# A change to a kernel

A Trainium2 kernel in raw Bass. Each change is traced through the code before it is run; then its result is given, and at the end why.

## The inputs

From the reference program:

~~~python
kernel_name = 'mk_lm_tower_d1_tok_ids4096_r4_ade688'
~~~

The reference program's inputs, by name, type and shape:

~~~text
x: int32 [16, 512]
L0_tok_W: float32 [1024, 4100]
L0_tok_b: float32 [1024]
L0_attn_Win: float32 [128, 1024]
L0_attn_bin: float32 [128]
L0_attn_ln1_w: float32 [4, 128]
L0_attn_ln1_b: float32 [4, 128]
L0_attn_phz_re: float32 [4, 128]
L0_attn_phz_im: float32 [4, 128]
L0_attn_lc_re: float32 [4, 128]
L0_attn_lc_im: float32 [4, 128]
L0_attn_sc_lin: float32 [4, 128]
L0_attn_ln2_w: float32 [4, 128]
L0_attn_ln2_b: float32 [4, 128]
L0_attn_W1: float32 [4, 512, 128]
L0_attn_b1: float32 [4, 512]
L0_attn_W2: float32 [4, 128, 512]
L0_attn_b2: float32 [4, 128]
L0_attn_lnl_w: float32 [128]
L0_attn_lnl_b: float32 [128]
L0_attn_Wout: float32 [1024, 128]
L0_attn_bout: float32 [1024]
L0_ffn_W: float32 [1024, 1024]
L0_ffn_bias: float32 [1024]
L0_ffn_A: float32 [16, 16, 1024]
L0_ffn_Bf: float32 [16, 1024, 16]
L0_ffn_coeffs: float32 [16]
L0_ffn_scales: float32 [16]
~~~

## The kernel

This version passes the check below. Parts that the changes do not touch are left out, as marked.

~~~python
import concourse.bass as bass
from concourse import mybir
from contextlib import ExitStack
P = 128
ABSMAX = bass.bass_isa.ReduceOp.absmax
VOCAB, DIM, DFF, DEPTH = 1024, 128, 512, 4
NSEQ, SEQ = 16, 512
ORDER = 4
EXP = 16 * 16
TILES = NSEQ * SEQ // P
TPS = SEQ // P
STEPS = 2 * TPS
ROUNDS = NSEQ // 2
ROWS = ORDER * (VOCAB + 1)
HALF = ROWS // 2
WIDE = VOCAB + DIM
RING = 2 * STEPS
# ... lines 18 to 29 left out
GATHERS = [
# ... lines 31 to 35 left out
    [[(4, 1)], [(5, 0), (3, 3), (4, 2)]],
    [[(5, 1)], [(6, 0), (4, 3), (5, 2), (6, 1)]],
# ... lines 38 to 71 stand in the diff
    f32, f16, bf16, i32 = mybir.dt.float32, mybir.dt.float16, mybir.dt.bfloat16, mybir.dt.int32
    u32 = mybir.dt.uint32
    ALU, ACT, AX = mybir.AluOpType, mybir.ActivationFunctionType, mybir.AxisListType
    HV = VOCAB // 2
    VC = VOCAB // P
    FC = DFF // P
    KC = EXP // P
    ctx = ExitStack()
    with ctx:
# ... lines 81 to 84 left out
        def sem(name):
            return ctx.enter_context(nc.semaphore(name))
# ... lines 87 to 97 left out
        we = sb("we", [P, VC, 2, VOCAB], f16)
# ... lines 99 to 103 left out
        G = sb("G", [P, RING, WIDE])
# ... lines 105 to 111 left out
        fg = sb("fg", [P, FC, SEQ])
# ... lines 113 to 116 left out
        AR = sb("AR", [P, 3 * VOCAB])
        tokb_row = sb("tokb_row", [P, WIDE])
        h2 = [AR[:, 0:VOCAB], AR[:, VOCAB:2 * VOCAB]]
        ez = AR[:, 2 * VOCAB:3 * VOCAB]
        ezT = [sb("ezT0", [P, 2, VOCAB], f16), sb("ezT1", [P, 2, VOCAB], f16)]
        oh = sb("oh", [P, HV])
# ... lines 123 to 129 left out
        TC = pb("TC", [P, SEQ])
        TF = pb("TF", [P, SEQ])
# ... lines 132 to 151 stand in the diff
        wof = bias_row
        weff = we[:, :, :, :].rearrange("p v h o -> p (v h o)").bitcast(f32).rearrange("p (v o) -> p v o", v=VC)
        wsum = [FO, FW]
        def S(n, w=DEPTH):
# ... lines 156 to 163 left out
        dmax, dmaxp, wpart = S(92, 3), S(96, 3), S(100, 4)
        bmax = S(104, 1)
# ... lines 166 to 174 stand in the diff
        s_mT, s_md, s_mo, s_mx = (sem(n) for n in ("max_turned", "max_diagonal", "max_spread", "max_known"))
        s_cp = [sem("comb_products_out0"), sem("comb_products_out1")]
        s_const = sem("consts")
        s_idx2 = sem("idx_offset")
        s_dv = sem("dve_setup")
        s_lo_chain = sem("vector_setup_chain")
        s_pl = sem("pool_setup")
        s_turns = sem("late_cos_sin")
        s_rad = sem("radius")
        s_pmag = sem("magnitude")
        s_winc, s_winp, s_winT, s_bpp, s_bp = (sem(n) for n in (
            "win_centred", "win_transposed", "win_t_copied", "bp_product", "bp_done"))
        s_ptp, s_pte, s_ptt, s_ptr = (sem(n) for n in (
            "ptab_product", "ptab_evacuated", "ptab_turned", "ptab_rows"))
        s_ptd = [sem("ptab_out0"), sem("ptab_out1")]
        s_ptl = sem("ptab_out_last")
        s_b1m, s_bom, s_lom = sem("b1_product"), sem("bo_product"), sem("lora_product")
        s_lbs, s_lad, s_max = sem("lora_b_weighted"), sem("lora_added"), sem("wmax_part")
        s_hi, s_lo, s_whi, s_wlo = sem("w_hi"), sem("w_lo"), sem("dense_hi"), sem("dense_lo")
        s_fill = sem("g_filled")
# ... lines 195 to 201 stand in the diff
            "stats", "meanvar", "vareps", "rstd", "z", "zT", "x", "rot", "scan", "prod", "y", "yT", "h"))
        f_st, f_mv, f_ve, f_rs, f_z, f_zT, f_zh, f_zl, f_f1, f_g, f_f2, f_y, f_yT, f_h = (sem("ffn_" + n) for n in (
            "stats", "meanvar", "vareps", "rstd", "z", "zT", "zh", "zl", "f1", "g", "f2", "y", "yT", "h"))
        l_nm = sem("last_shift")
        l_st, l_mv, l_ve, l_rs, l_z, l_zT, l_zh, l_zl = (sem("last_" + n) for n in (
            "stats", "meanvar", "vareps", "rstd", "z", "zT", "zh", "zl"))
        e_wo, e_h2, e_st, e_mv, e_ve, e_rs, e_z, e_zh, e_zl, e_T, e_mm, e_out = (sem("end_" + n) for n in (
            "wo", "h2", "stats", "meanvar", "vareps", "rstd", "z", "zh", "zl", "turned", "mm", "out"))
        s_out = [sem("out_dma0"), sem("out_dma1")]
        s_out_b = sem("out_dma_second_half")
        def after(eng, s, v):
            if not (isinstance(v, int) and v <= 0):
                eng.wait_ge(s, v)
        def held(eng, v):
            return v if isinstance(v, int) else eng.to_reg(v)
        class Round:
# ... lines 218 to 225 left out
            def end_mm(self, k):
                return 0 <= STEPS * (self.n - 1) + k - 1 < TILES
            def end_late(self, k):
                return 0 <= STEPS * (self.n - 1) + k - 2 < TILES
            def tiles(self, plan):
                got = [(STEPS * (self.n + 1) + j, q) for j, q in plan]
                return [(t, q) for t, q in got if t < TILES]
            def gathers(self, k, part):
# ... lines 234 to 243 stand in the diff
                plan = (STATS_FIRST if self.n == 0 else STATS)[k]
                return [t for t in (STEPS * (self.n + 1) + j for j in plan) if t < TILES]
# ... lines 246 to 249 left out
            def at(self, table, k, part=None):
                got = table.get(k, ([], [], []) if part is not None else []) if self.first else []
                return got if part is None or not self.first else got[part]
# ... lines 253 to 259 left out
        def _(sp):
            tokv = tok_w.rearrange("(v p) j -> p v j", p=P)
            def block_in(b):
                for half in range(2):
                    if b >= 2:
                        sp.wait_ge(s_ptp, 2 * (b - 2) + half + 1)
                    sp.dma_start(wblk[b % 2][half], tokv[:, 4 * half:4 * half + 4, 512 * b:512 * b + 512]).then_inc(s_wblk[b % 2][half], 16)
            sp.dma_start(idx_sb[:, :, :], idx).then_inc(s_idx, 16)
            sp.dma_start(tokb_row[:, 0:VOCAB], tok_b.partition_broadcast(P)).then_inc(s_tb, 16)
            sp.dma_start(par[:, :], cols).then_inc(s_par, 16)
            sp.dma_start(win_sb, win).then_inc(s_win, 16)
            sp.dma_start(bin_row[:, :], bin_.partition_broadcast(P)).then_inc(s_rows, 16)
            sp.dma_start(w1f, w1t).then_inc(s_w1, 16)
# ... lines 273 to 301 stand in the diff
                    sp.dma_start(comb_lo[rows, 0:VOCAB], tok_wt[rows, :]).then_inc(s_cw[q], 16)
                else:
                    sp.dma_start(comb_hi[rows.start - HALF:rows.stop - HALF, 0:VOCAB], tok_wt[rows, :]).then_inc(s_cw[q], 16)
            for q, n in COPY_ORDER:
# ... lines 306 to 316 stand in the diff
            rounds(sp, body)
            sp.wait_ge(s_out[0], 16 * TILES // 2)
            sp.wait_ge(s_out[1], 16 * TILES // 2)
            sp.wait_ge(s_out_b, 16 * TILES)
            for b in range(2):
                sp.wait_ge(s_ptd[b], 64)
            sp.wait_ge(s_ptl, 16)
            sp.wait_ge(s_cp[0], 16 * 7)
            sp.wait_ge(s_cp[1], 16 * 4)
# ... lines 326 to 328 left out
        def _(pool):
# ... lines 330 to 332 left out
            nc.gpsimd.memset(tokb_row[:, VOCAB:WIDE], 0.0).then_inc(s_one, 1)
# ... lines 334 to 341 left out
            def tokens(t, q):
                if q == 0:
                    pool.wait_ge(s_fill, t + 1)
                after(pool, s_g[t % STEPS], 64 * (t // STEPS) + 16 * q)
                gather(G[:, t % RING, 0:VOCAB], tok_wt, idx_sb[:, t, q:q + 1], s_g[t % STEPS])
            def projected(t, q):
                last = ((q + 1) * (VOCAB + 1) - 1) // 512
                pool.wait_ge(s_ptd[0], 16 * min(last // 2 + 1, 4))
                pool.wait_ge(s_ptd[1], 16 * min((last + 1) // 2, 4))
                if last == 8:
# ... lines 352 to 358 stand in the diff
                    pool.wait_ge(s_fill, t + 1)
                for n in (0, 1) if q < 2 else (2, 3):
                    pool.wait_ge(s_cw[n], 64)
# ... lines 362 to 368 stand in the diff
                else:
                    gather(G[:, t % RING, :], comb_hi, idx_hi[:, t, q - 2:q - 1], s_g[t % STEPS])
# ... lines 371 to 375 left out
            def rstd(n, tiles, mvsem, vesem, rssem, v, at=0):
                q = slice(at, at + tiles)
                pool.wait_ge(mvsem, v + 1)
                nc.gpsimd.tensor_tensor(ve[n][:, q], mv[n][:, q, 1], eps_t[:, 0:tiles], ALU.add).then_inc(vesem, 1)
                pool.wait_ge(vesem, v + 1)
                nc.gpsimd.tensor_tensor(rs[n][:, q], ve[n][:, q], mhalf[:, 0:tiles], ALU.pow).then_inc(rssem, 1)
# ... lines 382 to 390 left out
            def body(r):
                p = r.p
                for k in range(STEPS):
# ... lines 394 to 401 stand in the diff
                                    projected(t, q)
                        for t, q in r.gathers(k, part):
                            if t < 2 * STEPS:
                                continue
                            if t < 3 * STEPS and q < 2:
                                tokens(t, q)
                                if part == T:
# ... lines 409 to 450 left out
        def _(act):
            def fill(slot):
                nc.scalar.activation(G[:, slot, :], tokb_row[:, :], ACT.Copy).then_inc(s_fill, 1)
            act.wait_ge(s_tb, 16)
            act.wait_ge(s_one, 1)
            for t in range(TPS):
                fill(t)
            act.wait_ge(s_winp, 1)
# ... lines 459 to 468 stand in the diff
            def high(dst, src, n):
                nc.scalar.activation(dst, src, ACT.Identity, scale=wsc[:, n:n + 1]).then_inc(s_hi, 1)
            def rows_copied(b):
                act.wait_ge(s_ptt, b + 1)
                if b >= 2:
                    act.wait_ge(s_ptd[b % 2], 16 * (b // 2))
                    act.wait_ge(s_cp[b % 2], 16 * (b // 2 + (2 if b in (6, 8) else 0)))
# ... lines 476 to 496 stand in the diff
                act.wait_ge(s_ptp, 2 * b + 2)
                if b >= 2:
                    act.wait_ge(s_ptt, b - 1)
                nc.scalar.activation(ptT[b % 2][:, 0:n], FO[:, HV * (b % 2):HV * (b % 2) + n], ACT.Identity, bias=bp4).then_inc(s_pte, 1)
                if b >= 1:
                    rows_copied(b - 1)
                if b == 8:
                    rows_copied(8)
            def weights_high():
                act.wait_ge(s_scaled, 1)
# ... lines 507 to 513 stand in the diff
                nc.scalar.activation(we[:, LORA_ORDER[i], 0, :], wsum[i % 2][:, :], ACT.Identity, scale=wsc[:, 0:1]).then_inc(s_whi, 1)
            def body(r):
                p = r.p
                for k in range(STEPS):
                    u, uf, tau, L, Lf = STEPS * p + k, STEPS * p + k - 1, STEPS * (p - 1) + k, k // 2, (k - 1) % STEPS // 2
                    def x_conv():
# ... lines 520 to 525 stand in the diff
                        weights_high()
                        table_block(0)
                        table_block(1)
                    if r.ffn(k):
                        act.wait_ge(f_zT, uf + 1)
                        after(act, f_f1, 4 * uf)
# ... lines 532 to 538 stand in the diff
                        after(act, l_zT, 2 * (p - 1) + k)
# ... lines 540 to 543 left out
                    def last_high():
# ... lines 545 to 547 left out
                        nc.scalar.activation(lzh[k][:, :], TC[:, :], ACT.Copy, scale=ZUP).then_inc(l_zh, 1)
                    if r.last(k) and not r.ffn_first(k):
                        last_high()
                    def refill():
                        if r.end(k) and tau + RING < TILES:
                            act.wait_ge(e_h2, tau + 1)
# ... lines 554 to 559 stand in the diff
                                last_high()
                            act.wait_ge(f_f1, 4 * uf + c + 1)
                            after(act, f_f2, uf)
                            nc.scalar.activation(fg[:, c, :], F1[c % 2][:, :], ACT.Silu, bias=b1p[:, FC * Lf + c:FC * Lf + c + 1],
                                                 scale=wds[:, 1:2]).then_inc(f_g, 1)
                    def end_high():
                        act.wait_ge(e_T, tau + 1)
                        after(act, e_mm, 2 * tau - 2)
                        nc.scalar.activation(ezT[k % 2][:, 0, :], FW[:, :], ACT.Copy, scale=ZUP).then_inc(e_zh, 1)
                    if r.end(k) and not (k == 0 or r.ffn_first(k)):
                        end_high()
                    if r.ffn(k):
                        act.wait_ge(f_f2, uf + 1)
                        after(act, f_yT, uf)
# ... lines 574 to 588 stand in the diff
        @block.tensor
        def _(pe):
# ... lines 591 to 597 left out
            turn(FO, win_sb, VC).then_inc(s_winp, 1)
            pe.wait_ge(s_winT, 1)
            pe.wait_ge(s_par, 16)
# ... lines 601 to 603 left out
            def bias_products():
                pe.wait_ge(s_w1, 16)
# ... lines 606 to 610 left out
                pe.wait_ge(s_wo, 16)
# ... lines 612 to 615 left out
            def turn_block(b):
# ... lines 617 to 619 left out
                else:
                    pe.wait_ge(s_ptr, b - 1)
                at = HV * (b % 2)
                if b < 8:
                    turn(FW[:, at:at + HV], ptT[b % 2], 4).then_inc(s_ptt, 1)
# ... lines 625 to 627 left out
            def table_half(i):
# ... lines 629 to 640 left out
                last.then_inc(s_ptp, 1)
# ... lines 642 to 645 left out
            def direct(s):
                pe.wait_ge(s_bp, 1)
# ... lines 648 to 656 stand in the diff
                        turn(F1[half], G[:, tile, HV * half:HV * half + HV], 4).then_inc(s_dT, 1)
                    for half in range(2):
                        n = 2 * tile + half
                        pe.wait_ge(s_dc, n + 1)
                        for v in range(4):
                            last = mm(TC[:, P * t:P * t + P], GT[half][:, P * v:P * v + P], winT[:, 4 * half + v, :],
                                      start=half == 0 and v == 0, stop=half == 1 and v == 3)
                        last.then_inc(s_dp, 1)
            def turn_max(src):
                nc.tensor.transpose(F1[0][0:3, 0:P], src, ident[:, :]).then_inc(s_mT, 1)
            def spread_max(n):
                pe.wait_ge(s_md, n)
                mm(F1[1][:, 0:3], lzn[0:3, 0:P], dg[0:3, 0:3], start=True, stop=True).then_inc(s_mo, 1)
            bias_products()
            direct(0)
            def split3(dst, wh, wl, ah, al, start, stop):
                mm(dst, wh, ah, start=start, stop=False)
                mm(dst, wl, ah, start=False, stop=False)
# ... lines 675 to 681 stand in the diff
                    pe.wait_ge(s_pte, 9)
                    pe.wait_ge(s_ptr, 9)
                else:
                    pe.wait_ge(s_wlo, i - 1)
                for n in range(2):
                    o = slice(n * HV, n * HV + HV)
# ... lines 688 to 691 left out
            def body(r):
                p = r.p
                for k in range(STEPS + 1 if r.n == ROUNDS else STEPS):
                    u, uf, tau, Lf = STEPS * p + k, STEPS * p + k - 1, STEPS * (p - 1) + k, (k - 1) % STEPS // 2
                    def project():
                        s, t = k // TPS, k % TPS
                        pe.wait_ge(l_zl, 2 * (p - 1) + s + 1)
                        if tau == 0:
                            pe.wait_ge(s_wlo, VC)
                        after(pe, e_zh, tau)
                        after(pe, e_zl, tau)
                        for n in range(2):
                            o = slice(n * HV, n * HV + HV)
# ... lines 705 to 707 left out
                        last.then_inc(e_wo, 1)
# ... lines 709 to 714 stand in the diff
                        after(pe, f_h, uf)
                        turn(TF, fz, TPS).then_inc(f_zT, 1)
                    def z_last():
# ... lines 718 to 723 left out
                        else:
                            pe.wait_ge(c_h, u)
                        turn(TC, lzn, TPS).then_inc(l_zT, 1)
                    def end_half(n, v0=0, v1=VC):
                        tp = tau - 1
                        o = slice(n * HV, n * HV + HV)
                        if v0 == 0:
                            if n == 0:
                                if r.n == 1 and k == 1:
                                    pe.wait_ge(s_wlo, VC)
# ... lines 734 to 779 left out
                    if r.first and k == 0:
                        pe.wait_ge(s_max, 2)
# ... lines 782 to 789 left out
                    def set_up(part):
                        for i in r.at(HALVES, k, part):
                            table_half(i)
                        for i in r.at(LORA, k, part):
# ... lines 794 to 799 stand in the diff
                        up(0)
# ... lines 801 to 820 left out
                    if r.layers:
# ... lines 822 to 824 left out
                        turn(TC, cy, TPS).then_inc(c_yT, 1)
                    if dense:
                        end_half(1, 0, 1)
                    if r.ffn(k) and not (r.first and k == 1):
                        pe.wait_ge(f_y, uf + 1)
                        turn(TF, fy, TPS).then_inc(f_yT, 1)
                    if r.ffn(k) and r.end(k) and k == 0:
                        if dense:
                            end_half(1, 1, 3)
                        z_end()
                        if dense:
# ... lines 836 to 846 stand in the diff
            V = nc.vector
            done = [0]
            def chain(ins):
                done[0] += 1
                ins.then_inc(s_lo_chain, 1)
                dve.wait_ge(s_lo_chain, done[0])
            dve.wait_ge(s_idx, 16)
# ... lines 854 to 857 left out
            dve.wait_ge(s_par, 16)
# ... lines 859 to 861 left out
            dve.wait_ge(s_win, 16)
# ... lines 863 to 886 left out
            def largest_known(n, dst):
                dve.wait_ge(s_mT, n)
                chain(V.tensor_reduce(dg[0:3, 3:4], F1[0][0:3, 0:P], AX.X, ALU.max))
                V.tensor_scalar(dg[0:3, 0:3], ident[0:3, 0:3], dg[0:3, 3:4], None, ALU.mult).then_inc(s_md, 1)
                dve.wait_ge(s_mo, n)
                chain(V.tensor_copy(dst, F1[1][:, 0:3]))
                V.nop().then_inc(s_mx, 1)
# ... lines 894 to 972 left out
            def tile_stats(t):
                dve.wait_ge(s_g[t % STEPS], 64 * (t // STEPS + 1))
                n = t % STEPS
                for q in range(2):
                    last = V.bn_stats(st["i"][:, n, 6 * q:6 * q + 6], G[:, t % RING, q * HV:q * HV + HV])
                last.then_inc(i_st, 1)
                dve.wait_ge(s_const, 2)
                dve.wait_ge(i_st, t + 1)
                V.bn_aggr(mv["i"][:, n, :], st["i"][:, n, :]).then_inc(i_mv, 1)
            for t in range(TPS):
                tile_stats(t)
            def body(r):
                p = r.p
                for k in range(r.steps()):
                    u, uf, tau, L, Lf = STEPS * p + k, STEPS * p + k - 1, STEPS * (p - 1) + k, k // 2, (k - 1) % STEPS // 2
# ... lines 988 to 1025 left out
                    if r.first and k == 1:
# ... lines 1027 to 1031 left out
                        for t in range(TPS, STEPS):
                            tile_stats(t)
                    if layers and k < 2:
                        v = 2 * p + k
                        if r.first:
                            dve.wait_ge(s_dp, STEPS * (k + 1))
# ... lines 1038 to 1047 stand in the diff
                            slot = TPS * k + t
                            at = (STEPS * p + slot) % RING
                            row = TC[:, P * t:P * t + P] if r.first else G[:, at, VOCAB:WIDE]
# ... lines 1051 to 1095 left out
                    def ones():
                        dve.wait_ge(s_lom, VC)
                        V.memset(ez[:, 0:1], 1.0).then_inc(s_dv, 1)
# ... lines 1099 to 1110 left out
                    def lora_sum(i):
                        v, acc = LORA_ORDER[i], wsum[i % 2][:, :]
                        dve.wait_ge(s_weff, 16 * VC // 2)
                        dve.wait_ge(s_lom, i + 1)
                        if v > 0:
                            V.tensor_tensor(acc, weff[:, v, :], acc, ALU.add).then_inc(s_lad, 1)
                        else:
                            chain(V.tensor_tensor(acc, weff[:, 0, :], acc, ALU.add))
                            V.scalar_tensor_tensor(out=acc, in0=bias_row, scalar=ident[:, 0:1], in1=acc,
                                                   op0=ALU.mult, op1=ALU.add).then_inc(s_lad, 1)
                    def lora_low(i):
                        v, acc = LORA_ORDER[i], wsum[i % 2][:, :]
# ... lines 1123 to 1146 stand in the diff
                        chain(V.scalar_tensor_tensor(out=t1[:, 0:1], in0=dmax[:, 0:1], scalar=2.0, in1=t1[:, 0:1], op0=ALU.mult, op1=ALU.add))
                        chain(V.tensor_tensor(wmax[:, 0:1], t1[:, 0:1], bmax, ALU.max))
                        scale(0)
                    def out_half():
                        tp = tau - 1
                        dve.wait_ge(e_mm, 2 * tp + 1)
                        hb = h2[(k - 1) % 2][:, 0:HV]
                        V.scalar_tensor_tensor(out=hb, in0=FO[:, 0:HV], scalar=wds[:, 0:1], in1=hb, op0=ALU.mult, op1=ALU.add).then_inc(e_out, 1)
                    def conv_sum():
# ... lines 1156 to 1162 stand in the diff
                            back()
                        low_halves(False, True)
                        if r.end_mm(k):
                            out_half()
                        for t in r.stats_at(k)[:-1]:
                            tile_stats(t)
# ... lines 1169 to 1179 left out
                    else:
                        if end:
                            end_sum()
                        if r.first and k in (2, 3):
                            doubled(SEQ // 2, cm2, sm2, k, k + 1)
                            V.nop().then_inc(s_turns, 1)
                        if r.first and k == 0:
                            weights_prepared()
                            largest_known(1, wmax)
# ... lines 1189 to 1200 stand in the diff
                        if end:
                            end_z()
                        if r.ffn_first(k):
# ... lines 1204 to 1210 stand in the diff
                        if r.end_mm(k):
                            out_half()
                        if layers:
                            conv_sum()
# ... lines 1215 to 1233 stand in the diff
           L0_attn_b1, L0_attn_W2, L0_attn_b2, L0_attn_lnl_w, L0_attn_lnl_b, L0_attn_Wout, L0_attn_bout, L0_ffn_W,
           L0_ffn_bias, L0_ffn_A, L0_ffn_Bf, L0_ffn_coeffs, L0_ffn_scales):
# ... lines 1236 to 1267 left out
    ptab = nc.dram_tensor("ptab", (ROWS, DIM), mybir.dt.float32, kind="Internal").ap()
    comb_lo = nc.dram_tensor("comb_lo", (HALF, WIDE), mybir.dt.float32, kind="Internal").ap()
    comb_hi = nc.dram_tensor("comb_hi", (HALF, WIDE), mybir.dt.float32, kind="Internal").ap()
# ... lines 1271 to 1273 left out
~~~

## The check

Each version is built for the chip and then run in the instruction-level simulator with its race detector on. The run must end, and the outputs must be finite and agree with the reference within bounds. A version can fail by a data race, a semaphore race, a deadlock, NaN or inf, wrong values, a read of memory that it has not written, or a refusal by the build. The simulator fills memory that was never written with NaN and refuses most reads of bytes that still belong to an earlier tile. The race detector takes semaphore waits and drains, with what follows from them, as order. Queue order serves between TensorE's matmuls and transposes, except in the row-tile case below; on another engine it does not order a compute instruction's write after an earlier compute instruction's read, whatever the distance. It also counts as data races, when nothing orders them, two engines on one PSUM bank and 32-partition quadrant, reads included; two matmuls from different row tiles of one tiling mode into one bank and quadrant; and two Pool instructions in which different Q7 cores both read or both write the same 16 partitions, the cores being counted from each operand's start partition. A wait on an engine's compute instruction covers its earlier compute instructions. Most reads of SBUF or PSUM bytes last written under another tensor's name are refused, padding included.

## Change 1, to the kernel above

~~~diff
--- before.py
+++ after.py
@@ -38,34 +38,24 @@
     [[(5, 3)], [(7, 0), (6, 2), (7, 1), (6, 3)]],
 ]
 EARLY_TOKENS = [
-    [[], [(0, 0), (1, 0)]],
-    [[(2, 0)], [(3, 0), (0, 1), (1, 1), (2, 1), (3, 1), (0, 2), (1, 2)]],
-    [[(2, 2)], [(3, 2), (0, 3), (1, 3), (2, 3), (3, 3)]],
-    [[(4, 0)], [(5, 0), (6, 0), (7, 0)]],
-    [[(4, 1)], [(5, 1), (6, 1), (7, 1)]],
-    [[(4, 2)], [(5, 2), (6, 2), (7, 2)]],
-    [[(4, 3)], [(5, 3), (6, 3), (7, 3)]],
-    [[], []],
-]
-EARLY_PROJECTED = [
     [[], []],
     [[], []],
-    [[], [(0, 0), (1, 0), (2, 0), (3, 0)]],
-    [[], [(0, 1), (1, 1), (2, 1), (3, 1)]],
-    [[], [(0, 2), (1, 2), (2, 2), (3, 2)]],
-    [[], [(0, 3), (1, 3), (2, 3), (3, 3)]],
-    [[], [(4, 0), (5, 0), (6, 0), (7, 0)]],
-    [[(4, 1)], [(5, 1), (6, 1), (7, 1), (4, 2), (5, 2), (6, 2), (7, 2)]],
+    [[(0, 0)], [(1, 0), (2, 0), (3, 0), (0, 1)]],
+    [[(1, 1)], [(2, 1), (3, 1), (0, 2), (1, 2)]],
+    [[(2, 2)], [(3, 2), (0, 3), (1, 3), (2, 3), (3, 3)]],
+    [[(4, 0)], [(5, 0), (6, 0), (7, 0), (4, 1), (5, 1)]],
+    [[(6, 1)], [(7, 1), (4, 2), (5, 2), (6, 2), (4, 3), (5, 3)]],
+    [[(7, 2)], [(6, 3), (7, 3)]],
 ]
-LATE_PROJECTED = [[(-4, 3)], [(-3, 3), (-2, 3), (-1, 3)]]
 STATS = [[-2, -1], [], [], [0], [1], [2], [3], [4, 5]]
-STATS_FIRST = [[], [], [], [0, 1], [2, 3], [], [], [4, 5]]
-HALVES = {0: ([0, 1], [], [2, 3]), 1: ([4, 5], [], [6, 7]), 2: ([8], [9], [10, 11]), 3: ([12], [13], [14, 15, 16, 17])}
-BLOCKS = {2: [4, 5], 3: [6, 7, 8]}
+STATS_FIRST = [[], [], [], [], [], [0, 1], [2, 3], [4, 5]]
+HALVES = {0: ([], [], [0, 1, 2, 3]), 1: ([4, 5], [], [6, 7]), 2: ([8], [], [9, 10, 11]), 3: ([12], [], [13, 14, 15]), 4: ([16], [], [17])}
+BLOCKS = {1: [2, 3], 2: [4, 5], 3: [6, 7], 4: [8]}
+DIRECT = {(0, 5): [8, 9], (0, 6): [10, 11], (1, 0): [12, 13, 14, 15]}
 COPY_ORDER = [(q, n) for q in (2, 3, 0, 1) for n in range(4)]
-LORA = {5: ([], [0], [1]), 6: ([], [2], [3]), 7: ([4, 5], [6], [7])}
-LORA_EARLY = {6: [0, 1], 7: [4, 5]}
-LORA_LATE = {6: [2, 3], 7: [6, 7]}
+LORA = {5: ([], [], [0, 1]), 6: ([], [2], [3, 4]), 7: ([], [5], [6, 7])}
+LORA_EARLY = {(0, 6): [0, 1], (0, 7): [3, 4], (1, 0): [6, 7]}
+LORA_MID = {6: [2], 7: [5]}
 LORA_ORDER = [1, 2, 3, 4, 5, 6, 7, 0]
 def program(nc, idx, tok_wt, tok_w, cols, tok_b, win, bin_, w1t, w2t, woutt, bout, ffn_wt, ffn_bias,
             lora_a, lora_bt, out, ptab, comb_lo, comb_hi):
@@ -132,20 +122,22 @@
         F1 = [pb("F1a", [P, SEQ]), pb("F1b", [P, SEQ])]
         FO = pb("FO", [P, VOCAB])
         FW = pb("FW", [P, VOCAB])
-        wblk = [[we[:, 4 * b + 2 * n:4 * b + 2 * n + 2, :, :].rearrange("p a b c -> p (a b c)").bitcast(f32).rearrange("p (v j) -> p v j", v=4)
-                 for n in range(2)] for b in range(2)]
+        spare = G[:, RING - TPS:RING, :].rearrange("p t c -> p (t c)")
+        wblk = [[we[:, 4 + 2 * n:6 + 2 * n, :, :].rearrange("p a b c -> p (a b c)").bitcast(f32).rearrange("p (v j) -> p v j", v=4)
+                 for n in range(2)],
+                [spare[:, 4 * HV * n:4 * HV * n + 4 * HV].rearrange("p (v j) -> p v j", v=4) for n in range(2)]]
         wtail = sb("wtail", [P, VC, ORDER])
         dg = sb("dg", [P, 4])
-        GT = [AR[:, HV * n:HV * n + HV] for n in range(2)]
+        GT = [fg[:, n, :] for n in range(2)]
         ptT = [AR[:, VOCAB + HV * n:VOCAB + HV * n + HV] for n in range(2)]
-        pt_rows = [AR[:, 2 * VOCAB + HV * n:2 * VOCAB + HV * n + HV].rearrange("p (t d) -> p t d", t=4) for n in range(2)]
+        pt_rows = [AR[:, HV * n:HV * n + HV].rearrange("p (t d) -> p t d", t=4) for n in range(2)]
         win_sb = conv[:, 4:6, :].rearrange("p a b -> p (a b)")
         winT = ezT[0][:, :, :].rearrange("p a b -> p (a b)").bitcast(f32).rearrange("p (v d) -> p v d", v=VC)
         w1f = w2[:, :, :, :].rearrange("p a b c -> p (a b c)")
         la = AR[:, 0:2 * VOCAB].rearrange("p (k i) -> p k i", k=KC)
         lb = [AR[:, 2 * VOCAB:3 * VOCAB], ezT[1][:, :, :].rearrange("p a b -> p (a b)").bitcast(f32)]
         tmp = [fg[:, 2 * n:2 * n + 2, :].rearrange("p a b -> p (a b)") for n in range(2)]
-        tmp_late = [lb[1][:, HV * n:HV * n + HV] for n in range(2)]
+        tmp_late = [lb[0][:, HV * n:HV * n + HV] for n in range(2)]
         nsel, mix = oh[:, 0:P], oh[:, P:2 * P]
         bout_row = ezT[1][:, :, :].rearrange("p a b -> p (a b)").bitcast(f32)
         bias_row = lz[:, :, :].rearrange("p a b -> p (a b)").bitcast(f32)
@@ -166,9 +158,9 @@
         cm2, sm2 = S(108), S(112)
         def pcol(name, n=0, w=1):
             return par[:, PCOLS[name][0] + n:PCOLS[name][0] + n + w]
-        s_par, s_idx, s_rows, s_win, s_w1, s_wo, s_w2, s_weff, s_lora, s_bo = (
+        s_par, s_idx, s_rows, s_win, s_w1, s_wo, s_w2, s_weff, s_lora, s_lb, s_bo = (
             sem(n) for n in ("par_in", "idx_in", "rows_in", "win_in", "w1_in", "wo_in", "w2_in",
-                             "ffnw_in", "lora_in", "bout_in"))
+                             "ffnw_in", "lora_in", "lora_b_in", "bout_in"))
         s_wblk = [[sem("wblk_in%d%d" % (b, n)) for n in range(2)] for b in range(2)]
         s_tb, s_bf, s_wt = sem("tok_b_in"), sem("ffn_bias_in"), sem("wblk_tail_in")
         s_cw = [sem("comb_rows_copied%d" % q) for q in range(ORDER)]
@@ -195,7 +187,7 @@
         s_scaled = sem("w_scale")
         s_g = [sem("gathered_sum%d" % n) for n in range(STEPS)]
         s_gp = [sem("gathered_projected%d" % n) for n in range(STEPS)]
-        s_dT, s_dc, s_dp = sem("direct_turned"), sem("direct_copied"), sem("direct_product")
+        s_dT, s_dc, s_dp, s_dg = sem("direct_turned"), sem("direct_copied"), sem("direct_product"), sem("direct_in_ring")
         s_one = sem("constant_rows")
         i_st, i_mv, i_ve, i_rs, i_h = (sem("in_" + n) for n in ("stats", "meanvar", "vareps", "rstd", "h"))
         c_st, c_mv, c_ve, c_rs, c_z, c_zT, c_x, c_rot, c_scan, c_prod, c_y, c_yT, c_h = (sem("conv_" + n) for n in (
@@ -234,10 +226,10 @@
                 return [] if self.n == 0 else self.tiles(GATHERS[k][part])
             def early_tokens(self, k, part):
                 return self.tiles(EARLY_TOKENS[k][part]) if self.n == 0 else []
-            def early_projected(self, k, part):
-                if self.n == 0:
-                    return self.tiles(EARLY_PROJECTED[k][part])
-                return self.tiles(LATE_PROJECTED[part]) if self.n == 1 and k == 0 else []
+            def direct(self, k):
+                return DIRECT.get((self.n, k), [])
+            def lora_early(self, k):
+                return LORA_EARLY.get((self.n, k), [])
             def stats_at(self, k):
                 if k >= STEPS:
                     return []
@@ -273,29 +265,54 @@
             sp.dma_start(wof, woutt).then_inc(s_wo, 16)
             sp.dma_start(bout_row, bout.partition_broadcast(P)).then_inc(s_bo, 16)
             sp.dma_start(wtail[:, :, :], tokv[:, :, 8 * 512:ROWS]).then_inc(s_wt, 16)
+            def rows_out(b):
+                sp.wait_ge(s_ptr, b + 1)
+                w = ROWS - 8 * 512
+                if b == 8:
+                    sp.dma_start(ptab[8 * 512:ROWS, :], pt_rows[0][0:w, 0, :]).then_inc(s_ptl, 16)
+                    sp.dma_start(comb_hi[8 * 512 - HALF:HALF, VOCAB:WIDE], pt_rows[0][0:w, 0, :]).then_inc(s_cp[0], 16)
+                else:
+                    sp.dma_start(ptab[512 * b:512 * b + 512, :].rearrange("(t p) d -> p t d", p=P), pt_rows[b % 2]).then_inc(s_ptd[b % 2], 16)
+                    if b < 4:
+                        sp.dma_start(comb_lo[512 * b:512 * b + 512, VOCAB:WIDE].rearrange("(t p) d -> p t d", p=P), pt_rows[b % 2]).then_inc(s_cp[b % 2], 16)
+                    elif b == 4:
+                        sp.dma_start(comb_lo[4 * 512:HALF, VOCAB:WIDE], pt_rows[0][0:2, 0, :]).then_inc(s_cp[0], 16)
+                        sp.dma_start(comb_hi[0:P - 2, VOCAB:WIDE], pt_rows[0][2:P, 0, :]).then_inc(s_cp[0], 16)
+                        sp.dma_start(comb_hi[P - 2:4 * P - 2, VOCAB:WIDE].rearrange("(t p) d -> p t d", p=P), pt_rows[0][:, 1:4, :]).then_inc(s_cp[0], 16)
+                    else:
+                        sp.dma_start(comb_hi[512 * b - HALF:512 * b + 512 - HALF, VOCAB:WIDE].rearrange("(t p) d -> p t d", p=P), pt_rows[b % 2]).then_inc(s_cp[b % 2], 16)
             sp.wait_ge(s_g[STEPS - 1], 16)
             block_in(0)
             block_in(1)
             sp.wait_ge(s_lo, 1)
             sp.dma_start(w2[:, :, :, :], w2t).then_inc(s_w2, 16)
+            sp.wait_ge(s_lo, 2)
             for b in range(2, 8):
                 block_in(b)
-            sp.wait_ge(s_lo, 2)
-            sp.dma_start(bias_row, ffn_bias.partition_broadcast(P)).then_inc(s_bf, 16)
-            sp.wait_ge(s_dp, STEPS * 2)
+                if b >= 3:
+                    rows_out(b - 3)
+                if b == 3:
+                    sp.dma_start(bias_row, ffn_bias.partition_broadcast(P)).then_inc(s_bf, 16)
+                    sp.dma_start(lb[1], lora_bt[:, 1, :]).then_inc(s_lb, 16)
+                if b == 4:
+                    for v in range(0, VC // 2, 2):
+                        sp.dma_start(weff[:, v:v + 2, :], ffn_wt[:, v:v + 2, :]).then_inc(s_weff, 16)
+            sp.wait_ge(s_turns, 2)
+            sp.dma_start(lb[0], lora_bt[:, 0, :]).then_inc(s_lb, 16)
+            rows_out(5)
+            rows_out(6)
+            sp.wait_ge(s_ptp, 16)
+            for v in range(VC // 2, VC, 2):
+                sp.dma_start(weff[:, v:v + 2, :], ffn_wt[:, v:v + 2, :]).then_inc(s_weff, 16)
+            rows_out(7)
+            rows_out(8)
             sp.wait_ge(s_ptt, 9)
-            sp.dma_start(la, lora_a).then_inc(s_lora, 16)
             for b in range(2):
                 sp.wait_ge(s_ptd[b], 64)
             sp.wait_ge(s_ptl, 16)
             sp.wait_ge(s_cp[0], 16 * 7)
             sp.wait_ge(s_cp[1], 16 * 4)
-            sp.wait_ge(s_turns, 2)
-            for q in range(KC):
-                sp.dma_start(lb[q], lora_bt[:, q, :]).then_inc(s_lora, 16)
-            sp.wait_ge(s_ptp, 16)
-            for v in range(0, VC, 2):
-                sp.dma_start(weff[:, v:v + 2, :], ffn_wt[:, v:v + 2, :]).then_inc(s_weff, 16)
+            sp.dma_start(la, lora_a).then_inc(s_lora, 16)
             def copy_rows(q, n):
                 rows = slice((VOCAB + 1) * q + 256 * n, (VOCAB + 1) * q + (256 * n + 256 if n < 3 else VOCAB + 1))
                 if q < 2:
@@ -306,11 +323,11 @@
                 copy_rows(q, n)
             def body(r):
                 for k in range(r.steps()):
-                    if r.end_late(k):
+                    if r.end_late(k) and r.n >= 2:
                         tau = STEPS * (r.p - 1) + k - 2
                         sp.wait_ge(e_out, 2 * tau + 2)
                         sp.dma_start(out[bass.ds(tau * P, P), HV:VOCAB], oh[:, :]).then_inc(s_out_b, 16)
-                    if r.end_mm(k):
+                    if r.end_mm(k) and (r.n >= 2 or k == STEPS - 1):
                         tau = STEPS * (r.p - 1) + k - 1
                         sp.wait_ge(e_out, 2 * tau + 1)
                         sp.dma_start(out[bass.ds(tau * P, P), 0:HV], h2[(k - 1) % 2][:, 0:HV]).then_inc(s_out[(k - 1) % 2], 16)
@@ -352,7 +369,7 @@
                     pool.wait_ge(s_ptl, 16)
                 if q == 0:
                     pool.wait_ge(s_fill, t + 1)
-                after(pool, s_gp[t % STEPS], 64 * (t // STEPS - 1) + 16 * q)
+                after(pool, s_gp[t % STEPS], 16 * q)
                 gather(G[:, t % RING, VOCAB:WIDE], ptab[0:(q + 1) * (VOCAB + 1), :], idx_sb[:, t, q:q + 1], s_gp[t % STEPS])
             def whole(t, q):
                 if q == 0:
@@ -362,7 +379,7 @@
                 pool.wait_ge(s_cp[0], 16 * 7)
                 pool.wait_ge(s_cp[1], 16 * 4)
                 if t < 3 * STEPS:
-                    pool.wait_ge(s_gp[t % STEPS], 64 + 32)
+                    pool.wait_ge(s_gp[t % STEPS], 32)
                 after(pool, s_g[t % STEPS], 64 * (t // STEPS) + 16 * q)
                 if q < 2:
                     gather(G[:, t % RING, :], comb_lo, idx_sb[:, t, q:q + 1], s_g[t % STEPS])
@@ -394,8 +411,6 @@
                     def gathers(part):
                         for t, q in r.early_tokens(k, part):
                             tokens(t, q)
-                        for t, q in r.early_projected(k, part):
-                            projected(t, q)
                         if part == T and r.n == 1:
                             for t, q in r.gathers(k, E):
                                 if q < 2 and t >= 2 * STEPS:
@@ -459,10 +474,11 @@
             nc.scalar.activation(winT.rearrange("p v d -> p (v d)"), FO[:, :], ACT.Copy).then_inc(s_winT, 1)
             act.wait_ge(s_pmag, 1)
             nc.scalar.activation(rad, mag, ACT.Tanh).then_inc(s_rad, 1)
-            for t in range(TPS, RING):
+            for t in range(TPS, RING - TPS):
                 fill(t)
-            def direct_copied(s):
-                for n in range(STEPS * s, STEPS * s + STEPS):
+            act.wait_ge(s_bp, 1)
+            def direct_copied(first, last):
+                for n in range(2 * first, 2 * last + 2):
                     act.wait_ge(s_dT, n + 1)
                     after(act, s_dp, n - 1)
                     nc.scalar.activation(GT[n % 2], F1[n % 2][:, :], ACT.Copy).then_inc(s_dc, 1)
@@ -476,21 +492,8 @@
                 w = ROWS - 8 * 512
                 if b < 8:
                     nc.scalar.activation(pt_rows[b % 2].rearrange("p t d -> p (t d)"), FW[:, HV * (b % 2):HV * (b % 2) + HV], ACT.Copy).then_inc(s_ptr, 1)
-                    act.wait_ge(s_ptr, b + 1)
-                    nc.scalar.dma_start(ptab[512 * b:512 * b + 512, :].rearrange("(t p) d -> p t d", p=P), pt_rows[b % 2]).then_inc(s_ptd[b % 2], 16)
-                    if b < 4:
-                        nc.scalar.dma_start(comb_lo[512 * b:512 * b + 512, VOCAB:WIDE].rearrange("(t p) d -> p t d", p=P), pt_rows[b % 2]).then_inc(s_cp[b % 2], 16)
-                    elif b == 4:
-                        nc.scalar.dma_start(comb_lo[4 * 512:HALF, VOCAB:WIDE], pt_rows[0][0:2, 0, :]).then_inc(s_cp[0], 16)
-                        nc.scalar.dma_start(comb_hi[0:P - 2, VOCAB:WIDE], pt_rows[0][2:P, 0, :]).then_inc(s_cp[0], 16)
-                        nc.scalar.dma_start(comb_hi[P - 2:4 * P - 2, VOCAB:WIDE].rearrange("(t p) d -> p t d", p=P), pt_rows[0][:, 1:4, :]).then_inc(s_cp[0], 16)
-                    else:
-                        nc.scalar.dma_start(comb_hi[512 * b - HALF:512 * b + 512 - HALF, VOCAB:WIDE].rearrange("(t p) d -> p t d", p=P), pt_rows[b % 2]).then_inc(s_cp[b % 2], 16)
                 else:
                     nc.scalar.activation(pt_rows[0][0:w, 0, :], FW[0:w, 0:P], ACT.Copy).then_inc(s_ptr, 1)
-                    act.wait_ge(s_ptr, 9)
-                    nc.scalar.dma_start(ptab[8 * 512:ROWS, :], pt_rows[0][0:w, 0, :]).then_inc(s_ptl, 16)
-                    nc.scalar.dma_start(comb_hi[8 * 512 - HALF:HALF, VOCAB:WIDE], pt_rows[0][0:w, 0, :]).then_inc(s_cp[0], 16)
             def table_block(b):
                 n = 512 if b < 8 else ROWS - 8 * 512
                 act.wait_ge(s_bp, 1)
@@ -507,7 +510,7 @@
                 high(w1h[:, :], w1f, 1)
                 act.wait_ge(s_scaled, 2)
                 high(woh[:, :], wof, 2)
-            direct_copied(0)
+            direct_copied(0, TPS - 1)
             def dense_high(i):
                 act.wait_ge(s_lad, i + 1)
                 act.wait_ge(s_scaled, 3)
@@ -520,6 +523,9 @@
                         act.wait_ge(c_zT, u + 1)
                         after(act, c_yT, u)
                         nc.scalar.activation(cx, TC[:, :], ACT.Silu, bias=pcol("ln1_b", L), scale=pcol("ln1_w", L)).then_inc(c_x, 1)
+                    if r.n == 1 and k >= 2:
+                        act.wait_ge(e_out, 2 * (tau - 2) + 1)
+                        nc.scalar.dma_start(out[bass.ds((tau - 2) * P, P), 0:HV], h2[k % 2][:, 0:HV]).then_inc(s_out[k % 2], 16)
                     if r.layers and not r.ffn_first(k) and not (r.first and k == 1):
                         x_conv()
                     if r.first and k == 0:
@@ -532,7 +538,7 @@
                         nc.scalar.activation(fzh[:, :], TF[:, :], ACT.Copy, scale=ZUP).then_inc(f_zh, 1)
                     if r.ffn_first(k):
                         x_conv()
-                    for i in r.at(LORA_EARLY, k):
+                    for i in r.lora_early(k):
                         dense_high(i)
                     if r.last(k):
                         act.wait_ge(l_nm, 2 * (p - 1) + k + 1)
@@ -554,6 +560,9 @@
                             fill(k + STEPS * ((p + 1) % 2))
                     if k >= 2:
                         refill()
+                    if r.n == 1 and k >= 2:
+                        act.wait_ge(e_out, 2 * (tau - 2) + 2)
+                        nc.scalar.dma_start(out[bass.ds((tau - 2) * P, P), HV:VOCAB], oh[:, :]).then_inc(s_out_b, 16)
                     if r.ffn(k):
                         for c in range(FC):
                             if r.ffn_first(k) and c == 2:
@@ -574,15 +583,22 @@
                         nc.scalar.activation(fy[:, :], TF[:, :], ACT.Identity, bias=pcol("b2", Lf)).then_inc(f_y, 1)
                     if r.end(k) and (k == 0 or r.ffn_first(k)):
                         end_high()
+                    if r.first and k == 1:
+                        direct_copied(TPS, STEPS - 1)
+                        x_conv()
+                    for i in r.at(LORA_MID, k):
+                        dense_high(i)
+                    tiles = r.direct(k)
+                    if tiles:
+                        direct_copied(tiles[0], tiles[-1])
+                        act.wait_ge(s_dp, 2 * tiles[-1] + 2)
+                        nc.scalar.activation(G[:, tiles[0]:tiles[-1] + 1, VOCAB:WIDE], TC[:, 0:P * len(tiles)].rearrange("p (t d) -> p t d", d=P), ACT.Copy).then_inc(s_dg, 1)
                     for b in r.at(BLOCKS, k):
                         table_block(b)
-                    if r.first and k == 1:
-                        direct_copied(1)
-                        x_conv()
-                        table_block(2)
-                        table_block(3)
-                    for i in r.at(LORA_LATE, k):
-                        dense_high(i)
+                    if r.first and k == 4:
+                        act.wait_ge(s_ptp, 16)
+                        for t in range(RING - TPS, RING):
+                            fill(t)
                     if k < 2:
                         refill()
             rounds(act, body)
@@ -648,9 +664,10 @@
                 if s == 1:
                     pe.wait_ge(f_g, FC)
                     pe.wait_ge(c_h, 1)
-                for t in range(TPS):
-                    tile = TPS * s + t
-                    pe.wait_ge(s_g[tile], 64)
+                direct_tiles(range(TPS * s, TPS * s + TPS))
+            def direct_tiles(tiles):
+                for t, tile in enumerate(tiles):
+                    pe.wait_ge(s_g[tile % STEPS], 64 * (tile // STEPS + 1))
                     for half in range(2):
                         n = 2 * tile + half
                         after(pe, s_dc, n - 1)
@@ -675,7 +692,8 @@
                 return mm(dst, wh, al, start=False, stop=stop)
             def lora(i):
                 v, dst = LORA_ORDER[i], wsum[i % 2]
-                pe.wait_ge(s_lora, 16 * (1 + KC))
+                pe.wait_ge(s_lora, 16)
+                pe.wait_ge(s_lb, 16 * KC)
                 pe.wait_ge(s_lbs, 1)
                 pe.wait_ge(s_weff, 16 * VC // 2)
                 if i < 2:
@@ -709,6 +727,7 @@
                     def z_conv():
                         pe.wait_ge(c_z, u + 1)
                         after(pe, c_h, u)
+                        after(pe, s_dg, len([n for n in DIRECT if n < (r.n, k)]))
                         turn(TC, cz, TPS).then_inc(c_zT, 1)
                     def z_ffn():
                         pe.wait_ge(f_z, uf + 1)
@@ -794,6 +813,7 @@
                             lora(i)
                     set_up(0)
                     if r.first and k == 6:
+                        spread_max(2)
                         pe.wait_ge(s_mx, 2)
                     if r.ffn(k) and not (r.first and k == 1):
                         pe.wait_ge(f_zl, uf + 1)
@@ -836,11 +856,13 @@
                             end_half(1, 3)
                     elif dense:
                         end_half(1, 1)
+                    if r.direct(k):
+                        pe.wait_ge(c_h, u + 1)
+                        direct_tiles(r.direct(k))
                     set_up(2)
                     if r.first and k == 5:
                         pe.wait_ge(s_max, 3)
                         turn_max(dmaxp)
-                        spread_max(2)
             rounds(pe, body)
         @block.vector
         def _(dve):
@@ -1038,10 +1060,10 @@
                         else:
                             for t in range(TPS * v, TPS * v + TPS):
                                 dve.wait_ge(s_g[t % STEPS], 64 * (t // STEPS + 1))
-                                if r.n == 1:
-                                    dve.wait_ge(s_gp[t % STEPS], 64)
-                                elif r.n == 2:
-                                    dve.wait_ge(s_gp[t % STEPS], 64 + 32)
+                                if r.n == 2:
+                                    dve.wait_ge(s_gp[t % STEPS], 32)
+                            if r.n == 1:
+                                dve.wait_ge(s_dg, 2 + k)
                         dve.wait_ge(i_rs, TPS * v + TPS)
                         after(dve, f_h, u - 1)
                         for t in range(TPS):
@@ -1123,24 +1145,24 @@
                         dve.wait_ge(s_whi, i + 1)
                         V.scalar_tensor_tensor(out=we[:, v, 1, :], in0=acc, scalar=wsc[:, 0:1], in1=we[:, v, 0, :],
                                                op0=ALU.mult, op1=ALU.subtract).then_inc(s_wlo, 1)
-                    def largest_lora():
-                        dve.wait_ge(s_lora, 16 * (1 + KC))
+                    def largest_lora_b():
+                        dve.wait_ge(s_lb, 16 * KC)
                         dve.wait_ge(s_bf, 16)
                         chain(V.tensor_reduce(bmax, bias_row, AX.X, ALU.max, apply_absolute_value=True))
                         for q in range(KC):
                             chain(V.tensor_scalar(lb[q], lb[q], lw[:, q:q + 1], None, ALU.mult))
+                            chain(V.tensor_reduce(wpart[:, q:q + 1], lb[q], AX.X, ALU.max, apply_absolute_value=True))
+                        chain(V.tensor_tensor(dmaxp[:, 2:3], wpart[:, 0:1], wpart[:, 1:2], ALU.max))
+                    def largest_lora_a():
+                        dve.wait_ge(s_lora, 16)
+                        for q in range(KC):
                             chain(V.tensor_scalar(la[:, q, 1:VOCAB], la[:, q, 1:VOCAB], la[:, q, 0:1], None, ALU.subtract))
                             chain(V.memset(la[:, q, 0:1], 0.0))
                         V.nop().then_inc(s_lbs, 1)
                         chain(V.tensor_reduce(dmaxp[:, 1:2], la, AX.XY, ALU.max, apply_absolute_value=True))
-                        for q in range(KC):
-                            chain(V.tensor_reduce(wpart[:, q:q + 1], lb[q], AX.X, ALU.max, apply_absolute_value=True))
-                        chain(V.tensor_tensor(dmaxp[:, 2:3], wpart[:, 0:1], wpart[:, 1:2], ALU.max))
-                    def largest_dense():
-                        dve.wait_ge(s_weff, 16 * VC // 2)
-                        for q in range(VC // 2):
-                            chain(V.tensor_reduce(wpart[:, q:q + 1], weff[:, 2 * q:2 * q + 2, :], AX.XY, ALU.max, apply_absolute_value=True))
-                        V.tensor_reduce(dmaxp[:, 0:1], wpart, AX.X, ALU.max, apply_absolute_value=True).then_inc(s_max, 1)
+                    def largest_dense(q):
+                        dve.wait_ge(s_weff, 16 * (q + 1))
+                        chain(V.tensor_reduce(wpart[:, q:q + 1], weff[:, 2 * q:2 * q + 2, :], AX.XY, ALU.max, apply_absolute_value=True))
                     def dense_scale():
                         chain(V.tensor_tensor(t1[:, 0:1], dmax[:, 1:2], dmax[:, 2:3], ALU.mult))
                         chain(V.tensor_scalar(t1[:, 0:1], t1[:, 0:1], float(EXP), None, ALU.mult))
@@ -1156,7 +1178,13 @@
                         dve.wait_ge(c_yT, u + 1)
                         V.tensor_tensor(flat(hc), flat(hc), TC[:, :], ALU.add).then_inc(c_h, 1)
                     if end and k == 0:
+                        for i in r.lora_early(k):
+                            lora_sum(i)
                         low_halves(True, False)
+                        for i in r.lora_early(k):
+                            lora_low(i)
+                        if r.n == 1:
+                            ones()
                         if layers:
                             scans()
                         if layers:
@@ -1189,12 +1217,13 @@
                             scale(1)
                             scale(2)
                         if r.first and k == 6:
+                            largest_known(2, dmax)
                             dense_scale()
-                        for i in r.at(LORA_EARLY, k):
+                        for i in r.lora_early(k):
                             lora_sum(i)
                         if not r.ffn_first(k):
                             low_halves(not (r.first and k == 1), True)
-                        for i in r.at(LORA_EARLY, k):
+                        for i in r.lora_early(k):
                             lora_low(i)
                         if layers:
                             scans()
@@ -1204,7 +1233,7 @@
                             low_halves(False, True)
                         if layers:
                             back()
-                        for t in r.stats_at(k):
+                        for t in r.stats_at(k) if not r.first else []:
                             tile_stats(t)
                         if end:
                             end_low()
@@ -1215,19 +1244,22 @@
                         if r.first and k == 0:
                             stats_ffn(u, hc)
                             weights_low()
+                        if r.first:
+                            for t in r.stats_at(k):
+                                tile_stats(t)
+                            if k == 4:
+                                largest_lora_b()
+                            if k == 5:
+                                largest_lora_a()
+                                for q in range(VC // 2):
+                                    largest_dense(q)
+                                V.tensor_reduce(dmaxp[:, 0:1], wpart, AX.X, ALU.max, apply_absolute_value=True).then_inc(s_max, 1)
+                            for i in r.at(LORA_MID, k):
+                                lora_sum(i)
+                            for i in r.at(LORA_MID, k):
+                                lora_low(i)
                         if ffn and not (r.first and k == 1):
                             ffn_sum()
-                        if r.first and k == 4:
-                            largest_lora()
-                        if r.first and k == 5:
-                            largest_dense()
-                            largest_known(2, dmax)
-                        for i in r.at(LORA_LATE, k):
-                            lora_sum(i)
-                        for i in r.at(LORA_LATE, k):
-                            lora_low(i)
-                        if r.first and k == STEPS - 1:
-                            ones()
             rounds(dve, body)
 def kernel(x, L0_tok_W, L0_tok_b, L0_attn_Win, L0_attn_bin, L0_attn_ln1_w, L0_attn_ln1_b, L0_attn_phz_re,
            L0_attn_phz_im, L0_attn_lc_re, L0_attn_lc_im, L0_attn_sc_lin, L0_attn_ln2_w, L0_attn_ln2_b, L0_attn_W1,
~~~

### Trace

1. Hunks in order.
- Tables: EARLY_TOKENS moves later and EARLY_PROJECTED goes. DIRECT is added for tiles 8..15. HALVES, BLOCKS, the LORA tables and STATS_FIRST are rescheduled.
- Buffers: `wblk[0]` becomes `we[:, 4:8]`, and `wblk[1]` becomes `spare`, which is G slots 12..15. GT moves to `fg`, `pt_rows` to AR 0..1023 and `tmp_late` to `lb[0]`.
- Semaphores: new `s_lb` and `s_dg`.
- SP: `rows_out` takes the table row DMAs from ACT. The lora_b, weff and lora_a loads are reordered. Most round 1 output DMAs go to ACT.
- Pool: the `s_gp` thresholds drop by 64, and the early projected gathers go.
- ACT: fills of slots 12..15 come late. `direct_copied` takes a range, and a copy TC -> G increments `s_dg`.
- PE: `direct_tiles`, split lora waits, the `s_dg` wait in `z_conv`, and `spread_max(2)` at k=6.
- DVE: `s_dg` waits, split `largest_lora_*`, `largest_dense(q)` and new LORA placement.

2. Space and shape of `spare`. WIDE = 1152 and TPS = 4, so four slots give 4608 floats. Each half takes 4*512 = 2048, so two take 4096, and 4096 <= 4608. The tensor name stays G for both the DMA write and the PE read. It fits.

3. Can the late fill overwrite a block still being read? At k=4 ACT does `act.wait_ge(s_ptp, 16)` before `fill(t)` for 12..15. Sixteen halves are blocks 0..7, so every read of `wblk[1]` (blocks 1, 3, 5, 7) is past, and so are its loads. `s_fill` stays in order: 0..3, 4..11, 12..15. Pool's `tokens(12, 0)` comes at k=5 and waits `s_fill` 13. Closed by the `s_ptp` wait.

4. Can SP and ACT block each other over the table rows? `rows_copied(2)` runs in `table_block(3)` at k=1 and waits `s_ptd[0]` 16, from `rows_out(0)`. SP reaches that after `block_in(3)`, which needs `s_ptp` 4. PE supplies halves 0..3 at k=0. `rows_out(0)` needs `s_ptr` 1, from `rows_copied(0)` in `table_block(1)` at k=0. Middle: `block_in(6)` needs `s_ptp` 10, and HALVES gives half 9 at k=2. `rows_out(3)` needs `s_ptr` 4, from `table_block(4)` at k=2, which itself waits `s_ptd[1]` 16 from `rows_out(1)`. `block_in(7)` needs 12, also k=2, and `rows_out(4)` needs `table_block(5)`, k=2, with `s_ptd[0]` 32 from `rows_out(2)`. `rows_out(5)` and `rows_out(6)` follow `s_turns` 2, made by DVE at k=3, and blocks 6 and 7 are at k=3. Last: block 8's copy waits `s_ptd[0]` 64 and `s_cp[0]` 16*6 = 96. Rows 0, 2 and 6 give one increment of 16 each and row 4 gives three: 6*16 = 96. No cycle shows.

5. Is `s_cp[0]` ever waited on at a partial count while several DMAs fly? Row 4 issues three DMAs on it. The next wait, for b=6, is 16*(3+2) = 80, the whole of rows 0, 2 and 4. Each intermediate threshold equals everything issued so far, because `rows_out(b)` needs the `s_ptr` that follows it. This one is sound.

6. The same question for `s_lb`. Two DMAs, lb[1] and lb[0], each add 16, and both waits are `16 * KC` = 32 with KC = 2. That is the full total. `s_lora` has one DMA and a wait of 16. Sound.

7. The same question for `s_weff`. SP at b == 4 runs `for v in range(0, VC // 2, 2)`, so v = 0 and v = 2. These are two DMAs issued back to back, each `.then_inc(s_weff, 16)`, with no wait between. After `s_ptp` 16, v = 4 and v = 6 follow, again back to back. SP never waits on `s_weff`. The total is 64. The old DVE code waited `16 * VC // 2` = 64 once. The new code is
`dve.wait_ge(s_weff, 16 * (q + 1))`
`chain(V.tensor_reduce(wpart[:, q:q + 1], weff[:, 2 * q:2 * q + 2, :], ...))`
for q = 0..3: thresholds 16, 32, 48, 64.
For q = 0 the DMAs v=0 and v=2 may both be in flight. Sixteen SDMA engines each add 1 per DMA, and the two sets of increments mix. The value 16 can be ten increments of one DMA and six of the other, while part of weff[:, 0:2, :] has not landed. The Trainium skill's DMA page states this hazard: when two in-flight DMAs share a semaphore, the later one's early completions can fill the count. It also states that DMAs on one issuing engine do not complete in FIFO order. For q = 2 the threshold 48 is ambiguous in the same way between v=4 and v=6.

8. Does some other wait already order these loads before DVE reaches q = 0? `largest_dense` follows `largest_lora_a` at k == 5, whose `dve.wait_ge(s_lora, 16)` shows that SP issued `la`. SP issued `la` after all four weff loads, but issue is not completion. The waits SP took between the first weff load and `la` are on `s_ptr`, `s_ptt`, `s_ptd`, `s_ptl`, `s_cp`, `s_ptp` and `s_turns`, none of them incremented by a weff load. PE's `lora` waits `s_weff` 64, but it starts only at k=5 `set_up(2)`, and DVE takes nothing from it before `largest_dense`. Nothing printed orders them. Thresholds 16 and 48 can thus be met by different increments on every schedule the detector considers, whatever the real timing. The neighbouring thresholds 32 and 64 are whole batches.

9. Remaining places. `weff[:, 0:4]` no longer overlaps `wblk`, and 4:8 is loaded after `s_ptp` 16, so both writes are free. GT in `fg`: `direct_copied` waits `s_dp`, and a later Silu write waits `f_f1`, which follows the PE reads in queue order. The TC copy is held by `act.wait_ge(s_dp, 2 * tiles[-1] + 2)`, and `z_conv` waits `s_dg` with the count of earlier DIRECT keys: 0, 1 at (0,6), 2 at (0,7) and (1,0), 3 after. DVE's `s_dg` 2 + k gives 2 and 3, matching tiles 8..11 and 12..15. The `s_gp` thresholds, now 16*q and 32, match one reuse fewer per slot. The lines of the round 1 output waits on DVE are left out.

10. Weighing. No cycle and no space fault appears. The standing fault is the partial wait on `s_weff`. It does not depend on timing luck for a detector that asks which increments can meet the wait. It also leaves the read of `weff[:, 0:2, :]` unordered, but the ambiguous wait comes just before that read. The forecast is a semaphore race at `largest_dense(0)`, with a data race on weff as the second possibility.

Verdict before the run: it fails with a semaphore race (chance of passing: 12 in 100).

### Result

The version failed with a data race.

~~~text
RaceCondition: Single-core race (core 0)
READ(ezT0) without proper synchronization with prior op WRITE(ezT0) which is DVE instruction #603, but this READ is only synchronized with DVE instructions through #593.
Prior Instruction I-15057 : DVE TensorScalarPtr wait:S[end_zh]>=1 out=[dt.float16@ezT0_set+1024:[[2048, 128], [1, 1024]]] in=[dt.float32@FW_set:[[1024, 128], [1, 1024]], 256, dt.float16@ezT0_set:[[2048, 128], [1, 1024]]] op0=AluOpType.mult reverse0=False op1=AluOpType.subtract reverse1=False apply_transpose=False is_tensor_scalar_addr=False is_scalar_tensor_tensor=True is_tensor_tensor_scan=False negate_second_output=False  update:S[end_zl]++1
Current Instruction I-6645 :  PE Matmult wait:S[direct_copied]>=26 out=[dt.float32@TC_set:[[512, 128], [1, 128]]] in=[dt.float32@ezT0_set+512:[[1024, 128], [1, 128]], dt.float32@fg_set+512:[[2048, 128], [1, 128]]] start_tensor_calc=False stop_tensor_calc=False tile_size=(128, 128) tile_position=(0, 0) 
~~~

## Trying a fix

PE's current matmul waits `s_dc` 26: n = 25, tile 12, half 1. Its offset 512 is `winT[:, 4, :]`, a view of `ezT[0]`. The prior instruction, DVE #603, wrote `ezT[0][:, 1, :]` after `e_zh` 1; the read covers DVE only through #593. `DIRECT[(1, 0)]` sets this off: tiles 12..15 need `winT` when tile 0's end phase reuses it. ACT's `end_high()` also overwrites half 0's weights first, so a wait alone would keep wrong values. Repair must finish the products before both writes. Moving `end_high()` below the `s_dp` 32 wait does so; DVE follows through `e_zh`, and the gather schedule stays. `z_last` likely reuses `TC` without `s_dg`, so it gets `z_conv`'s wait. Step 7's partial `s_weff` wait also becomes 64.

~~~diff
--- before.py
+++ after.py
@@ -582,6 +582,4 @@
                         after(act, f_yT, uf)
                         nc.scalar.activation(fy[:, :], TF[:, :], ACT.Identity, bias=pcol("b2", Lf)).then_inc(f_y, 1)
-                    if r.end(k) and (k == 0 or r.ffn_first(k)):
-                        end_high()
                     if r.first and k == 1:
                         direct_copied(TPS, STEPS - 1)
@@ -594,4 +592,6 @@
                         act.wait_ge(s_dp, 2 * tiles[-1] + 2)
                         nc.scalar.activation(G[:, tiles[0]:tiles[-1] + 1, VOCAB:WIDE], TC[:, 0:P * len(tiles)].rearrange("p (t d) -> p t d", d=P), ACT.Copy).then_inc(s_dg, 1)
+                    if r.end(k) and (k == 0 or r.ffn_first(k)):
+                        end_high()
                     for b in r.at(BLOCKS, k):
                         table_block(b)
@@ -743,4 +743,5 @@
                         else:
                             pe.wait_ge(c_h, u)
+                        after(pe, s_dg, len([n for n in DIRECT if n < (r.n, k)]))
                         turn(TC, lzn, TPS).then_inc(l_zT, 1)
                     def end_half(n, v0=0, v1=VC):
@@ -1162,5 +1163,5 @@
                         chain(V.tensor_reduce(dmaxp[:, 1:2], la, AX.XY, ALU.max, apply_absolute_value=True))
                     def largest_dense(q):
-                        dve.wait_ge(s_weff, 16 * (q + 1))
+                        dve.wait_ge(s_weff, 16 * VC // 2)
                         chain(V.tensor_reduce(wpart[:, q:q + 1], weff[:, 2 * q:2 * q + 2, :], AX.XY, ALU.max, apply_absolute_value=True))
                     def dense_scale():
~~~

ACT passes `s_dp` 32 before writing `ezT[0]`, and DVE's low half waits for that write, so every `winT` read comes first. The new order could deadlock only if PE's `c_h` wait followed DVE's low half; coverage through #593, before #603, puts that increment earlier. The `s_dg` counts equal those of `z_conv`, and all four `weff` loads are issued before `la`. The remaining risk is a fault in later rounds, in left-out lines, that this race hid. Chance of passing: 69 in 100.

The patched version passed the check.

The run confirms that the fault is cured (the patched version was not run on a chip). The move of `end_high()` is what orders the reported read. The patch orders more than that: 64 for each `largest_dense(q)` takes back the change's waits by batch, and the `z_last` wait guesses at left-out order. Neither hunk was tested alone. "could deadlock only if" is too narrow: PE's `s_g` waits, now ahead of `end_high()`, could also have closed a cycle; none did. "Repair must finish the products before both writes" is too strict: weights kept in bytes that the end stage does not write would also do, where there is room.

## Why change 1 failed

The deciding rule, from the message and the code, is that an overwrite must follow the last read of the old bytes. Before the change, direct products covered only tiles 0 to 7, in the set-up and round 0, so `winT` was dead when the end stage took `ezT[0]` in round 1. A chip would be harmed: by code order, half 0 of tiles 12 to 15 meets ACT's new bytes whatever the timing.

The trace in hindsight. Step 9 closed the direct path on GT, TC, `z_conv` and `s_dg`, and never asked about the other operand, `winT[:, 4 * half + v, :]`. The printed `winT = ezT[0]...`, the `(1, 0)` entry of `DIRECT`, and `end_high()` standing above `direct_copied` on ACT showed the fault.

Steps 7, 8 and 10 forecast a semaphore race on `s_weff`, and step 10's "no space fault" passed over the reuse of `ezT[0]`. The failing run went past those waits, at k = 5 of round 0, and was stopped by another fault in round 1. Step 8's "Nothing printed orders them" was also too quick. The Trainium skill's DMA page says a semaphore increment lands only after every earlier write from that SDMA engine, across its queues. DVE first waits for all 16 of `la`, issued after the four weff loads. If `la` uses all 16 engines, which its 128 partitions suggest, the weff data has landed by then. The mixed-increment warning is real, but that earlier wait likely covers it here. "On every schedule" was unfounded, and the patched version, which waits for 64, does not test the old thresholds.

To carry over. When setup work is moved into a later round, list every operand it still reads, resolve each to its underlying buffer, and check, through the waits and each engine's program order, that no steady-state writer of those bytes comes between the write of the value needed and the last such read.
